# A change to a kernel

A Trainium2 kernel in raw Bass. Each change is traced through the code before it is run; then its result is given, and at the end why.

## The inputs

From the reference program:

~~~python
kernel_name = 'mk_adaln_d1_jaxref_r8_43ea11'
~~~

The reference program's inputs, by name, type and shape:

~~~text
L0_attn_x: float32 [4, 512, 256]
L0_attn_wq: float32 [256, 256]
L0_attn_wk: float32 [256, 64]
L0_attn_wv: float32 [256, 64]
L0_attn_wo: float32 [256, 256]
L0_ffn_gate_w: float32 [16, 256]
L0_ffn_expert_up_w: float32 [16, 352, 256]
L0_ffn_expert_down_w: float32 [16, 256, 176]
L0_ffn_shared_up_w: float32 [704, 256]
L0_ffn_shared_down_w: float32 [256, 352]
L0_c: float32 [4, 256]
L0_wmod: float32 [256, 1536]
~~~

## The kernel

This version passes the check below. Parts that the changes do not touch are left out, as marked.

~~~python
from contextlib import ExitStack
import numpy as np
import concourse.bass as bass
from concourse import mybir
P = 128
ALU = mybir.AluOpType
ACT = mybir.ActivationFunctionType
AX = mybir.AxisListType
F32 = mybir.dt.float32
I32 = mybir.dt.int32
U32 = mybir.dt.uint32
BF16 = mybir.dt.bfloat16
B, T, D = 4, 512, 256
NH, NKV, HD = 32, 8, 8
REP = NH // NKV
DC = D // P
QT = T // P
NT = B * QT
GH = NKV // 2
HH = NH // 2
E, I = 16, 176
G, TOPG, TOPK = 4, 2, 4
I1 = I - P
SCHUNKS = (P, P, 2 * I - 2 * P)
PARTS = 3
PR = PARTS * PARTS * HD
KR = PR + PARTS
EPS = 1e-5
NEG = -1e30
REGION = B * T + P
TILES = B * T * TOPK // P + E - 1
XT, YO = 8, 4
I2 = I // 2
ROW = D + 1 + E
DUMMY = E * REGION
ARENA = 40609
SCALE = float(HD) ** -0.5
SA, CA, GA, SB, CB, GB = (DC * n for n in range(6))
HALVES = 2 * B
GROUPS = [(q, kt) for q in range(QT) for kt in (q, *range(q))]
NG = len(GROUPS)
E_TOT = NG * GH
FIRST = {q: GROUPS.index((q, q)) for q in range(QT)}
S_HEADS = {0: 4, 1: 2, 2: 1, 3: 1}
S_PAIRS = {q: HH // (2 * S_HEADS[q]) for q in range(QT)}
S_BASE = {q: sum(S_PAIRS[k] for k in range(q)) for q in range(QT)}
S_TOT = sum(S_PAIRS.values())
WEIGH = {n: (1, n + 8) if n < 2 else (0, n - 2) for n in range(NG)}
LEAVE = {1: (1, 3), 2: (0, 0), 4: (0, 1), 7: (0, 2)}
SLOTS = 4
QBUF = 3
def adaln_block(nc, x, wq, wk, wv, wo, gate_t, up_t, down_t, shared_up_t, shared_down_t, c_t, wmod, out):
    q_parts = nc.dram_tensor("q_parts", (B, 2, PARTS, HD, HH * T), BF16, kind="Internal").ap()
    k_parts = nc.dram_tensor("k_parts", (B, PARTS, 2, HD, GH * T), BF16, kind="Internal").ap()
    mod_rows = nc.dram_tensor("mod_rows", (B, 4 * D), F32, kind="Internal").ap()
    x_rows = nc.dram_tensor("x_rows", (DUMMY + P, ROW), F32, kind="Internal").ap()
    y_sum = [nc.dram_tensor(f"y_sum{i}", (B * T + P, D), F32, kind="Internal").ap() for i in range(2)]
    y_values = nc.dram_tensor("y_values", (2, GH, REP, HD, T), F32, kind="Internal").ap()
    y_totals = nc.dram_tensor("y_totals", (2, GH * REP, T), F32, kind="Internal").ap()
    y_inverse = nc.dram_tensor("y_inverse", (2, GH * REP, T), F32, kind="Internal").ap()
    with ExitStack() as ctx:
        def sb(name, shape, dt=F32):
            return ctx.enter_context(nc.sbuf_tensor(name, shape, dt))
        def sem(name):
            return ctx.enter_context(nc.semaphore(name))
        bank = ctx.enter_context(nc.psum_tensor("bank", [P, 8, 512], F32))
        ident = sb("ident", [P, P])
        ident_bf = sb("ident_bf", [P, P], BF16)
        mask_qk = sb("mask_qk", [P, REP, P], BF16)
        earlier = sb("earlier", [P, E, E], BF16)
# ... lines 71 to 74 left out
        X = sb("X", [P, NT, D])
# ... lines 76 to 83 left out
        def region(start):
            place = [start]
            def take(*dims, dt=F32):
                n = int(np.prod(dims))
                words = n // 2 if dt == BF16 else n
                piece = arena[:, place[0]:place[0] + words]
                place[0] += words
                assert place[0] <= arena.shape[1]
                if dt != F32:
                    piece = piece.bitcast(dt)
                names = "abcd"[:len(dims)]
                return piece.rearrange(f"p ({' '.join(names)}) -> p {' '.join(names)}", **dict(zip(names, dims)))
            return take
        take = region(0)
        probs = take(SLOTS, GH, T)
        Q = [take(HH, T, dt=BF16) for i in range(QBUF)]
        K = [take(GH, T, dt=BF16) for i in (2, 0, 1)]
        K = [K[1], K[2], K[0]]
        take = region(23552)
# ... lines 103 to 106 left out
        V_AT, O_AT = 30369, 34465
        take = region(V_AT)
        V = take(NT, NKV, 32)
        O = [take(REP, T) for s in range(2)]
        Yp = [take(T) for k in range(2)]
        Y = [take(T) for s in range(2)]
        prod = Yp[0].rearrange("p (i d) -> p i d", i=2)
        negm = [sb(f"negm{s}", [P, QT, HH]) for s in range(2)]
# ... lines 115 to 118 left out
        nm_rows = [nm_row, nm_row2]
        take = region(0)
        wmod_sb = take(DC, 6 * D)
        parts = [take(3, PARTS, T, dt=BF16) for i in range(2)]
        take = region(26001)
        hT = [take(DC, T) for i in range(2)]
        res = take(3, T)
        wq_sb = take(DC, D)
        wk_sb = take(DC, NKV * HD)
        wv_sb = take(DC, NKV * HD)
        c_sb = take(DC, B)
        sc_sb = take(DC, B)
        take = region(O_AT)
        xn = take(QT, D)
        row_mod = take(4, D)
        row_abs = take(2, D)
        row_sgn = take(2, D)
        counts_i = take(3 * E + TOPK + 2 * TILES + 1).bitcast(I32)
        take = region(0)
        y_back = take(B, 2, QT, D)
        take = region(0)
# ... lines 140 to 142 left out
        take = region(V_AT)
# ... lines 144 to 182 left out
        q_out = [sem(f"q_out{i}") for i in range(2)]
# ... lines 184 to 192 left out
        def credit():
            given[0] += 1
            return credits[:, given[0]:given[0] + 1]
# ... lines 196 to 200 left out
        def above(eng, signal, count):
            if count > 0:
                eng.wait_ge(signal, count)
        def layer_norm(dve, b, to):
            for i in range(QT):
                st = nc.vector.bn_stats(ln_st[:, i, :], X[:, b * QT + i, :])
            st.then_inc(s["soft"], 1)
            dve.wait_ge(s["soft"], 3 * b + 1)
            for i in range(QT):
                ag = nc.vector.bn_aggr(ln_mv[:, i, :], ln_st[:, i, :])
            ag.then_inc(s["ln_stats"], 1)
            dve.wait_ge(s["ln_sdev"], b + 1)
            nc.vector.reciprocal(ln_rs[:, :], ln_sd[:, :]).then_inc(s["soft"], 2)
            dve.wait_ge(s["soft"], 3 * b + 3)
            above(dve, s["tr_done"], b)
            for i in range(QT):
                last = nc.vector.tensor_scalar(to(i), X[:, b * QT + i, :], ln_mv[:, i, 0:1], ln_rs[:, i:i + 1],
                                               ALU.subtract, ALU.mult)
            last.then_inc(s["xn_ready"], 1)
        MISC, OBANK = 7, 6
# ... lines 221 to 231 left out
        def pairs_after(q, slot):
            n = (q + 1) * GH
            return range(slot * S_PAIRS[q] // n, (slot + 1) * S_PAIRS[q] // n)
        def turn_banks(b):
            return ((0, 1), 2) if b == 0 else ((3, 4), 5) if b == 1 else ((7, 6), 7)
        def norm_start(dve, b0, b1):
            for t in range(b0 * QT, b1 * QT):
                last = nc.vector.bn_stats(norm_st[:, t, :], X[:, t, :])
            last.then_inc(s["norm_st"], 1)
            dve.wait_ge(s["norm_st"], 1 + (b0 > 0))
            for t in range(b0 * QT, b1 * QT):
                last = nc.vector.bn_aggr(norm_mv[:, t, :], norm_st[:, t, :])
            last.then_inc(s["norm_mv"], 1)
            dve.wait_ge(s["norm_mv"], 1 + (b0 > 0))
            for t in range(b0 * QT, b1 * QT):
                last = nc.vector.scalar_tensor_tensor(out=rows[:, t, 0:D], in0=X[:, t, :], scalar=norm_mv[:, t, 0:1],
                                                      in1=gate_bc[:, t // QT, 3, :], op0=ALU.subtract, op1=ALU.mult)
            last.then_inc(s["centred"], 1)
        def deviation2(act, b0, b1):
            act.wait_ge(s["norm_mv"], 1 + (b0 > 0))
            nc.scalar.activation(norm_sd[:, b0 * QT:b1 * QT], norm_mv[:, b0 * QT:b1 * QT, 1], ACT.Sqrt,
                                 bias=eps[:, :]).then_inc(s["ln_sdev"], 1)
# ... lines 254 to 264 left out
        PLACE = {}
        at_ = 0
# ... lines 267 to 274 left out
        with nc.Block() as block:
            @block.sync
            def _(sp):
                def load_x(b):
                    sp.dma_start(X[:, b * QT:b * QT + QT, :], x[b].rearrange("(t p) d -> p t d", p=P)).then_inc(x_in[b], 16)
                def store_parts(b):
                    i = b % 2
                    sp.wait_ge(s["low_done"], b + 1)
                    sp.dma_start(q_parts[b].rearrange("h j d (n t) -> (d n) (h j) t", n=HH),
                                 parts[i][:, 0:2, :, :].rearrange("p h j t -> p (h j) t")).then_inc(q_out[i], 16)
                    sp.dma_start(k_parts[b].rearrange("j h d (g t) -> (h d g) j t", g=GH),
                                 parts[i][0:64, 2, :, :]).then_inc(q_out[i], 16)
                def load_half(u):
                    b, h, i = u // 2, u % 2, u % QBUF
                    for n in range(PARTS):
                        rows_ = slice(PARTS * HD * n, PARTS * HD * n + PARTS * HD)
                        sp.dma_start(Q[i][rows_, :, :].rearrange("p n t -> p (n t)"),
                                     q_parts[b, h].rearrange("j d m -> (j d) m")).then_inc(q_in[i], 16)
                        sp.dma_start(K[i][rows_, :, :].rearrange("p g t -> p (g t)"),
                                     k_parts[b, n, h].unsqueeze(0).to_broadcast([PARTS, HD, GH * T])).then_inc(k_in[i], 16)
                def put_negm(u, q):
                    n = QT * u + q
                    sp.wait_ge(s["nm_split"], 4 * n + 4)
                    for j in range(PARTS):
                        sp.dma_start(Q[u % QBUF][PR + j:PR + j + 1, :, q * P:q * P + P],
                                     nm_parts[q % 2][:, j, :]).then_inc(nm_in[q % 2], 16)
# ... lines 301 to 334 left out
                sp.dma_start(wo_sb[:, :, :], wo.rearrange("(s p) n -> p s n", p=P)).then_inc(s["wo_in"], 16)
                sp.dma_start(gate_sb[:, :, :], gate_t.rearrange("(c p) e -> p c e", p=P)).then_inc(s["gate_in"], 16)
                store_parts(0)
                store_parts(1)
                sp.wait_ge(q_out[0], 32)
                sp.wait_ge(s["k_ones"], QBUF)
                load_half(0)
                load_half(1)
                store_parts(2)
                store_parts(3)
                sp.wait_ge(q_out[1], 32)
                load_half(2)
                sp.wait_ge(s["gate_rows"], 1)
                sp.dma_start(mod_rows, row_mod[0:B, :, :].rearrange("p m d -> p (m d)")).then_inc(s["gate_out"], 16)
                sp.wait_ge(s["gate_out"], 16)
                sp.dma_start(gate_bc[:, :, :, :].rearrange("p b m d -> p (b m d)"),
                             mod_rows.rearrange("b m -> (b m)").unsqueeze(0).to_broadcast([P, B * 4 * D])
                             ).then_inc(s["gate_bc"], 16)
                for q in range(QT - 1):
                    put_negm(0, q)
                sp.dma_start(ws_up, shared_up_t.rearrange("(c p) n -> p c n", p=P)).then_inc(s["ws_up_in"], 16)
                for k, w in enumerate(SCHUNKS):
                    sp.dma_start(ws_down[0:w, k, :], shared_down_t[k * P:k * P + w, :]).then_inc(s["ws_in"], 16)
# ... lines 358 to 400 left out
                def load(t):
                    row = sp.value_load(tile_row[0:1, t:t + 1], min_val=0, max_val=DUMMY)
                    sp.dma_start(xt[t % XT], x_rows[bass.ds(row, P), :]).then_inc(xt_in[t % XT], 16)
# ... lines 404 to 422 left out
            def _(pe):
                def turn_x(b):
                    pe.wait_ge(s["xn_ready"], b + 1)
                    above(pe, s["h_ready"], DC * b)
                    for c in range(DC):
                        for i in range(QT):
                            last = nc.tensor.transpose(bank[:, c, i * P:i * P + P], xn[:, i, c * P:c * P + P], ident[:, :])
                    last.then_inc(s["tr_done"], 1)
                def project_in(b):
                    q0 = 2 if b % 2 == 0 else 6
                    h_ = hT[b % 2]
                    pe.wait_ge(s["h_ready"], DC * b + DC)
                    if b == 1:
                        pe.wait_ge(s["mod_used"], 2)
                    above(pe, s["res1"], b - 1)
                    for m in range(2):
                        for c in range(DC):
                            last = nc.tensor.matmul(bank[:, q0 + m, :], wq_sb[:, c, m * P:m * P + P], h_[:, c, :],
                                                    start=(c == 0), stop=(c == DC - 1))
                    last.then_inc(s["qkv_done"], 1)
                    above(pe, s["v_done"], b)
                    for i in range(QT):
                        for c in range(DC):
                            last = nc.tensor.matmul(bank[:, 5, i * 64:i * 64 + 64], h_[:, c, i * P:i * P + P],
                                                    wv_sb[:, c, :], start=(c == 0), stop=(c == DC - 1),
                                                    skip_group_check=True)
                    last.then_inc(s["qkv_done"], 1)
                    above(pe, s["res1"], b)
                    for c in range(DC):
                        last = nc.tensor.matmul(bank[0:64, 4, :], wk_sb[:, c, :], h_[:, c, :],
                                                start=(c == 0), stop=(c == DC - 1))
                    last.then_inc(s["qkv_done"], 1)
                def gate_rows():
                    pe.wait_ge(s["wg_in"], 16)
                    for k in range(2):
                        for c in range(DC):
                            last = nc.tensor.matmul(bank[0:B, 6 + k, :], sc_sb[:, c, :],
                                                    wmod_sb[:, c, GA * P + 512 * k:GA * P + 512 * k + 512],
                                                    start=(c == 0), stop=(c == DC - 1))
                    last.then_inc(s["gate_mm"], 1)
                def scores_for_max(u, q, i):
                    b, h, k = u // 2, u % 2, u % QBUF
                    if (q, i) == (0, 0):
                        pe.wait_ge(q_in[k], 48 * (u // QBUF + 1))
                        pe.wait_ge(k_in[k], 48 * (u // QBUF + 1))
                    heads, n = S_HEADS[q], (q + 1) * P
                    pair = S_TOT * u + S_BASE[q] + i
                    buf = 2 * (pair % 2)
                    above(pe, s["s_free"], pair - 1)
                    for j in range(2):
                        for c in range(heads):
                            head = (2 * i + j) * heads + c
                            nc.tensor.matmul(bank[:, buf + j, c * n:c * n + n], Q[k][0:PR, head, q * P:q * P + P],
                                             K[k][0:PR, head // REP, 0:n], start=(c == 0), stop=False,
                                             skip_group_check=True)
                        view = bank[:, buf + j, 0:heads * n].rearrange("p (i n) -> p i n", i=heads)
                        last = nc.tensor.matmul(view[:, :, n - P:n], ident_bf[:, :], mask_qk[:, 0:heads, :],
                                                start=False, stop=True, skip_group_check=True)
                    last.then_inc(s["s_ready"], 1)
# ... lines 482 to 501 left out
                def turn_max(u, q):
                    use = misc_use["turn", u, q]
                    pe.wait_ge(s["s_free"], S_TOT * u + S_BASE[q] + S_PAIRS[q])
                    above(pe, s["misc_free"], use)
                    nc.tensor.transpose(bank[0:HH, MISC, 0:P], negm[u % 2][:, q, :], ident[:, :]).then_inc(s["misc_ready"], 1)
                def project(b, w):
                    use = misc_use["project", b, w]
                    pe.wait_ge(s["y_ready"], 2 * b + 2)
                    above(pe, s["misc_free"], use)
                    for i in range(2):
                        t = (2 * w + i) * P
                        for h in range(2):
                            last = nc.tensor.matmul(bank[:, MISC, i * D:i * D + D], Y[h][:, t:t + P], wo_sb[:, h, :],
                                                    start=(h == 0 and i == 0), stop=(h == 1), skip_group_check=True)
                    last.then_inc(s["misc_ready"], 1)
                def half(u):
                    for n, (q, kt) in enumerate(GROUPS):
                        for g in range(GH):
                            slot = GH * (n - FIRST[q]) + g
                            scores(u, n, g)
                            if g == 0:
                                back_, m = WEIGH[n]
                                if u - back_ >= 0:
                                    weigh_values(u - back_, m)
                            if u + 1 < HALVES:
                                for i in pairs_after(q, slot):
                                    scores_for_max(u + 1, q, i)
                            if (n, g) == (0, 2):
                                turn_max(u, QT - 1)
                            elif kt == q and g == 2 and u + 1 < HALVES:
                                turn_max(u + 1, q - 1)
                            if u % 2 == 0 and u > 0 and (n, g) in ((9, 1), (9, 3)):
                                project(u // 2 - 1, g // 2)
# ... lines 535 to 541 left out
                last.then_inc(s["mod_done"], 1)
                pe.wait_ge(s["const_done"], 1)
                turn_x(0)
                turn_x(1)
                pe.wait_ge(s["w_in"], 48)
                for b in range(B):
                    project_in(b)
                    if b + 2 < B:
                        turn_x(b + 2)
                pe.wait_ge(s["wo_in"], 16)
                pe.wait_ge(s["h_ready"], DC * B)
                pe.wait_ge(s["res1"], B)
                pe.wait_ge(s["v_done"], B)
                pe.wait_ge(s["consts"], 1)
                for q in range(QT):
                    for i in range(S_PAIRS[q]):
                        scores_for_max(0, q, i)
                    if q == 1:
                        gate_rows()
                        pe.wait_ge(s["gate_rows"], 1)
                    if q > 0:
                        turn_max(0, q - 1)
                for u in range(HALVES):
                    half(u)
                pe.wait_ge(s["s_free"], S_TOT * HALVES)
# ... lines 567 to 685 left out
                def expert_of(t):
                    return pe.value_load(tile_expert[0:1, t:t + 1], min_val=0, max_val=E - 1)
# ... lines 688 to 729 left out
            def _(act):
                def deviation(b):
                    act.wait_ge(s["ln_stats"], b + 1)
                    nc.scalar.activation(ln_sd[:, :], ln_mv[:, :, 1], ACT.Sqrt,
                                         bias=eps[:, :]).then_inc(s["ln_sdev"], 1)
                def modulate(b):
                    act.wait_ge(s["tr_done"], b + 1)
                    above(act, s["qkv_done"], 3 * (b - 1))
                    for c in range(DC):
                        nc.scalar.activation(hT[b % 2][:, c, :], bank[:, c, :], ACT.Identity,
                                             bias=mod[:, SA + c, b:b + 1],
                                             scale=mod[:, CA + c, b:b + 1]).then_inc(s["h_ready"], 1)
                act.wait_ge(s["c_in"], 16)
                nc.scalar.activation(sc_sb, c_sb, ACT.Silu).then_inc(s["silu_c"], 1)
                deviation(0)
                act.wait_ge(s["mod_used"], 2)
                modulate(0)
                deviation(1)
                modulate(1)
                deviation(2)
                for b in range(B):
                    mine = parts[b % 2]
                    q0 = 2 if b % 2 == 0 else 6
                    act.wait_ge(s["qkv_done"], 3 * b + 1)
                    if b >= 2:
                        act.wait_ge(q_out[b % 2], 32 * (b // 2))
                    nc.scalar.activation(mine[:, 0:2, 0, :], bank[:, q0:q0 + 2, :], ACT.Copy).then_inc(s["qkv_high"], 1)
                    act.wait_ge(s["qkv_done"], 3 * b + 2)
                    if b == 0:
                        act.wait_ge(s["v_ones"], 1)
                    nc.scalar.activation(V[:, b * QT:b * QT + QT, :, 0:HD],
                                         bank[:, 5, 0:QT * 64].rearrange("p (t g d) -> p t g d", t=QT, g=NKV),
                                         ACT.Copy).then_inc(s["v_done"], 1)
                    act.wait_ge(s["qkv_done"], 3 * b + 3)
                    nc.scalar.activation(mine[0:64, 2, 0, :], bank[0:64, 4, :], ACT.Copy).then_inc(s["qkv_high"], 1)
                    if b + 2 < B:
                        modulate(b + 2)
                    act.wait_ge(s["res1"], b + 1)
                    nc.scalar.activation(mine[:, 0:2, 1, :], res[:, 0:2, :], ACT.Copy).then_inc(s["mid_done"], 1)
                    nc.scalar.activation(mine[0:64, 2, 1, :], res[0:64, 2, :], ACT.Copy).then_inc(s["mid_done"], 1)
                    if b == 0:
                        deviation(3)
                def out_of_psum(u, q):
                    h = u % 2
                    cum = NG * u + FIRST[q] + q + 1
                    act.wait_ge(s["av_done"], cum)
                    if q == 0:
                        above(act, y_out[h], 128 * (u // 2))
                    if (u, q) == (0, 0):
                        act.wait_ge(s["counted"], 1)
                        act.wait_ge(s["gate_out"], 16)
                    nc.scalar.activation(O[h][:, :, q * P:q * P + P],
                                         bank[:, OBANK, :].rearrange("p (r t) -> p r t", r=REP),
                                         ACT.Copy).then_inc(s["o_free"], 1)
                def half(u):
                    for n, (q, kt) in enumerate(GROUPS):
                        group = NG * u + n
                        above(act, s["av_done"], group - SLOTS + 1)
                        for g in range(GH):
                            tile = E_TOT * u + GH * n + g
                            act.wait_ge(s["st_ready"], tile + 1)
                            nc.scalar.activation(probs[:, group % SLOTS, g, :], bank[:, 4 + tile % 2, :], ACT.Exp,
                                                 scale=SCALE).then_inc(s["st_free"], 1)
                            if g == 1 and n in LEAVE:
                                back_, left = LEAVE[n]
                                if u - back_ >= 0:
                                    out_of_psum(u - back_, left)
                        if u == HALVES - 1 and n == FIRST[QT - 1]:
                            deviation2(act, 0, B - 1)
                act.wait_ge(q_out[0], 64)
                act.wait_ge(q_out[1], 64)
                act.wait_ge(s["gate_mm"], 1)
                for u in range(HALVES):
                    half(u)
# ... lines 804 to 814 left out
                def exponential(m):
                    act.wait_ge(s["subtracted"], m + 1)
                    nc.scalar.activation(rt[:, 0], rt[:, 0], ACT.Exp).then_inc(s["exp_l"], 1)
# ... lines 818 to 880 left out
            def _(gp):
                n = [0]
                def step(ins):
                    n[0] += 1
                    ins.then_inc(s["pchain"], 1)
                    gp.wait_ge(s["pchain"], n[0])
                def low(b):
                    mid, low_ = parts[b % 2][:, :, 1, :], parts[b % 2][:, :, 2, :]
                    gp.wait_ge(s["mid_done"], 2 * b + 2)
                    nc.gpsimd.tensor_tensor(low_[:, 0:2], res[:, 0:2, :], mid[:, 0:2], ALU.subtract)
                    nc.gpsimd.tensor_tensor(low_[0:64, 2], res[0:64, 2, :], mid[0:64, 2],
                                            ALU.subtract).then_inc(s["low_done"], 1)
# ... lines 893 to 897 left out
                def split(u, q):
                    k = QT * u + q
                    row, to = nm_rows[q % 2], nm_parts[q % 2]
                    gp.wait_ge(s["misc_free"], misc_use["turn", u, q] + 1)
                    above(gp, nm_in[q % 2], 48 * (k // 2))
                    nc.gpsimd.tensor_copy(to[:, 0, :], row[:, :]).then_inc(s["nm_split"], 1)
                    gp.wait_ge(s["nm_split"], 4 * k + 1)
                    nc.gpsimd.tensor_tensor(nm_res[:, :], row[:, :], to[:, 0, :], ALU.subtract).then_inc(s["nm_split"], 1)
                    gp.wait_ge(s["nm_split"], 4 * k + 2)
                    nc.gpsimd.tensor_copy(to[:, 1, :], nm_res[:, :]).then_inc(s["nm_split"], 1)
                    gp.wait_ge(s["nm_split"], 4 * k + 3)
                    nc.gpsimd.tensor_tensor(to[:, 2, :], nm_res[:, :], to[:, 1, :], ALU.subtract).then_inc(s["nm_split"], 1)
                    gp.wait_ge(s["nm_split"], 4 * k + 4)
                step(nc.gpsimd.memset(ident[:, :], 0.0))
                nc.gpsimd.affine_select(out=ident[:, :], in_=ident[:, :], compare_op=ALU.not_equal, fill=1.0,
                                        base=0, pattern=[[-1, P]], channel_multiplier=1).then_inc(s["const_done"], 1)
                gp.wait_ge(s["xn_ready"], 1)
                nc.gpsimd.memset(V, 1.0).then_inc(s["v_ones"], 1)
                gp.wait_ge(s["v_ones"], 1)
                for i in range(QBUF):
                    nc.gpsimd.memset(K[i][64:96, :, :], 1.0).then_inc(s["k_ones"], 1)
                    gp.wait_ge(s["k_ones"], i + 1)
                low(0)
                gp.wait_ge(s["const_done"], 1)
                step(nc.gpsimd.tensor_copy(ident_bf[:, :], ident[:, :]))
                step(nc.gpsimd.memset(mask_qk[:, :, :], 0.0))
                nc.gpsimd.affine_select(out=mask_qk[:, :, :], in_=mask_qk[:, :, :], compare_op=ALU.is_ge,
                                        fill=NEG, base=0, pattern=[[0, REP], [-1, P]],
                                        channel_multiplier=1).then_inc(s["consts"], 1)
                for b in range(1, B):
                    low(b)
                step(nc.gpsimd.memset(before_bf[:, :], 1.0))
                step(nc.gpsimd.memset(ones_bf[:, :], 1.0))
                step(nc.gpsimd.memset(earlier[:, :, :], 1.0))
                step(nc.gpsimd.affine_select(out=before_bf[:, :], in_=before_bf[:, :], compare_op=ALU.is_gt,
                                             fill=0.0, base=0, pattern=[[1, P]], channel_multiplier=-1))
                step(nc.gpsimd.affine_select(out=earlier[:, :, :], in_=earlier[:, :, :], compare_op=ALU.is_gt,
                                             fill=0.0, base=0, pattern=[[1, E], [-1, E]], channel_multiplier=0))
                at_ = 0
                for step_, num, cm in ((REGION, E, 0), (P, E, 0), (P, NT, 1), (1, TOPK, 0), (1, TILES, 0),
                                       (P, TILES, 0), (0, 1, 1)):
                    step(nc.gpsimd.iota(counts_i[:, at_:at_ + num], [[step_, num]], 0, cm))
                    at_ += num
                nc.gpsimd.tensor_copy(counts[:, :], counts_i[:, :]).then_inc(s["counted"], 1)
                for q in range(QT - 1):
                    split(0, q)
                for u in range(HALVES):
                    for q in range(QT):
                        for g in range(GH):
# ... lines 947 to 980 left out
            def _(dve):
                def norm(b):
                    dve.wait_ge(x_in[b], 16)
                    layer_norm(dve, b, lambda i: xn[:, i, :])
                def residue(b):
                    q0 = 2 if b % 2 == 0 else 6
                    dve.wait_ge(s["qkv_high"], 2 * b + 2)
                    above(dve, s["low_done"], b)
                    mine = parts[b % 2]
                    nc.vector.tensor_tensor(res[:, 0:2, :], bank[:, q0:q0 + 2, :], mine[:, 0:2, 0, :], ALU.subtract)
                    nc.vector.tensor_tensor(res[0:64, 2, :], bank[0:64, 4, :], mine[0:64, 2, 0, :],
                                            ALU.subtract).then_inc(s["res1"], 1)
                def gate_rows():
                    dve.wait_ge(s["gate_mm"], 1)
                    gates = (bank[0:B, 6, 0:D], bank[0:B, 7, D:2 * D])
                    for k, g_ps in enumerate(gates):
                        nc.vector.tensor_scalar(row_sgn[0:B, k, :], g_ps, 0.0, 2.0, ALU.is_ge, ALU.mult)
                        last = nc.vector.tensor_scalar(row_abs[0:B, k, :], g_ps, -1.0, 0.25, ALU.mult, ALU.max)
                    link(dve, last)
                    for k, g_ps in enumerate(gates):
                        last = nc.vector.tensor_tensor(row_abs[0:B, k, :], g_ps, row_abs[0:B, k, :], ALU.max)
                    nc.vector.tensor_copy(row_mod[0:B, 2, :], bank[0:B, 6, D:2 * D])
                    link(dve, nc.vector.tensor_scalar(row_mod[0:B, 3, :], bank[0:B, 7, 0:D], 1.0, None, ALU.add))
                    nc.vector.scalar_tensor_tensor(out=row_mod[0:B, 0:2, :], in0=row_sgn[0:B], scalar=-1.0,
                                                   in1=row_abs[0:B], op0=ALU.add,
                                                   op1=ALU.mult).then_inc(s["gate_rows"], 1)
                def maxima(u, q, i):
                    heads, n = S_HEADS[q], (q + 1) * P
                    pair = S_TOT * u + S_BASE[q] + i
                    buf = 2 * (pair % 2)
                    dve.wait_ge(s["s_ready"], pair + 1)
                    view = bank[:, buf:buf + 2, 0:heads * n].rearrange("p j (i n) -> p j i n", i=heads)
                    to = negm[u % 2][:, q, 2 * i * heads:2 * i * heads + 2 * heads].rearrange("p (j i) -> p j i", j=2)
                    nc.vector.tensor_reduce(to, view, AX.X, ALU.max, negate=True).then_inc(s["s_free"], 1)
                def take_max(u, q):
                    k = QT * u + q
                    dve.wait_ge(s["misc_ready"], misc_use["turn", u, q] + 1)
                    above(dve, s["nm_split"], 4 * (k - 1))
                    nc.vector.tensor_copy(nm_rows[q % 2][:, :], bank[0:HH, MISC, 0:P]).then_inc(s["misc_free"], 1)
                def invert(u):
                    dve.wait_ge(t_in[u % 2], 16 * (u // 2 + 1))
                    nc.vector.reciprocal(inverse, totals).then_inc(s["inverted"], 1)
                def normalise(u):
                    dve.wait_ge(y_in[u % 2], 32 * (u // 2 + 1))
                    nc.vector.tensor_tensor(Y[u % 2][:, :], Yp[0][:, :], Yp[1][:, :], ALU.mult).then_inc(s["y_ready"], 1)
# ... lines 1026 to 1037 left out
                def half(u):
                    for n, (q, kt) in enumerate(GROUPS):
                        for g in range(GH):
                            slot = GH * (n - FIRST[q]) + g
                            if u + 1 < HALVES:
                                for i in pairs_after(q, slot):
                                    maxima(u + 1, q, i)
                            if (n, g) == (0, 2):
                                take_max(u, QT - 1)
                            elif kt == q and g == 2 and u + 1 < HALVES:
                                take_max(u + 1, q - 1)
                            if u > 0 and (n, g) == (5, 2):
                                invert(u - 1)
                            if u > 0 and (n, g) == (8, 2):
                                normalise(u - 1)
                            if u % 2 == 0 and u > 0 and (n, g) in ((9, 1), (9, 3)):
                                residual(u // 2 - 1, g // 2)
                            if u == HALVES - 1 and (n, g) == (1, 0):
                                dve.wait_ge(s["x2_ready"], 2 * (B - 1))
                                norm_start(dve, 0, B - 1)
# ... lines 1058 to 1060 left out
                mod_ps = bank[:, 7, 0:2 * DC * B].rearrange("p (m b) -> p m b", b=B)
                nc.vector.tensor_copy(mod[:, SA:SA + DC, :], mod_ps[:, SA:SA + DC, :]).then_inc(s["mod_used"], 1)
                nc.vector.tensor_scalar(mod[:, CA:CA + DC, :], mod_ps[:, CA:CA + DC, :], 1.0, None,
                                        ALU.add).then_inc(s["mod_used"], 1)
                norm(1)
                norm(2)
                residue(0)
                norm(3)
                for b in range(1, B):
                    residue(b)
                for q in range(QT):
                    for i in range(S_PAIRS[q]):
                        maxima(0, q, i)
                    if q == 1:
                        gate_rows()
                    if q > 0:
                        take_max(0, q - 1)
                for u in range(HALVES):
# ... lines 1079 to 1081 left out
                def step(ins):
                    count[0] += 1
                    ins.then_inc(s["route"], 1)
                    dve.wait_ge(s["route"], count[0])
                def over(a, k):
                    return a.unsqueeze(2).to_broadcast([P, QT, k])
# ... lines 1088 to 1238 left out
def kernel(L0_attn_x, L0_attn_wq, L0_attn_wk, L0_attn_wv, L0_attn_wo, L0_ffn_gate_w, L0_ffn_expert_up_w,
# ... lines 1240 to 1258 left out
    args = [nc.dram_tensor(k, v.shape, mybir.dt.from_np(v.dtype), kind="ExternalInput").ap() for k, v in arrays.items()]
    out = nc.dram_tensor("out", (B, T, D), F32, kind="ExternalOutput").ap()
# ... lines 1261 to 1264 left out
~~~

## The check

Each version is built for the chip and then run in the instruction-level simulator with its race detector on. The run must end, and the outputs must be finite and agree with the reference within bounds. A version can fail by a data race, a semaphore race, a deadlock, NaN or inf, wrong values, a read of memory that it has not written, or a refusal by the build. The simulator fills memory that was never written with NaN and refuses most reads of bytes that still belong to an earlier tile.

## Change 1, to the kernel above

~~~diff
--- before.py
+++ after.py
@@ -119,7 +119,7 @@
         nm_rows = [nm_row, nm_row2]
         take = region(0)
         wmod_sb = take(DC, 6 * D)
-        parts = [take(3, PARTS, T, dt=BF16) for i in range(2)]
+        parts = [region(at_)(3, PARTS, T, dt=BF16) for at_ in (16384, 23552)]
         take = region(26001)
         hT = [take(DC, T) for i in range(2)]
         res = take(3, T)
@@ -129,7 +129,7 @@
         c_sb = take(DC, B)
         sc_sb = take(DC, B)
         take = region(O_AT)
-        xn = take(QT, D)
+        xn = [take(QT, D) for i in range(2)]
         row_mod = take(4, D)
         row_abs = take(2, D)
         row_sgn = take(2, D)
@@ -212,7 +212,7 @@
             dve.wait_ge(s["ln_sdev"], b + 1)
             nc.vector.reciprocal(ln_rs[:, :], ln_sd[:, :]).then_inc(s["soft"], 2)
             dve.wait_ge(s["soft"], 3 * b + 3)
-            above(dve, s["tr_done"], b)
+            above(dve, s["tr_done"], b - 1)
             for i in range(QT):
                 last = nc.vector.tensor_scalar(to(i), X[:, b * QT + i, :], ln_mv[:, i, 0:1], ln_rs[:, i:i + 1],
                                                ALU.subtract, ALU.mult)
@@ -232,6 +232,10 @@
         def pairs_after(q, slot):
             n = (q + 1) * GH
             return range(slot * S_PAIRS[q] // n, (slot + 1) * S_PAIRS[q] // n)
+        def first_bank(u, pair):
+            return (6 if u == 0 else 2) * (pair % 2)
+        def max_place(u, q):
+            return bank[0:HH, 5, 2 * P:3 * P] if u == 0 and q < QT - 1 else bank[0:HH, MISC, 0:P]
         def turn_banks(b):
             return ((0, 1), 2) if b == 0 else ((3, 4), 5) if b == 1 else ((7, 6), 7)
         def norm_start(dve, b0, b1):
@@ -335,23 +339,25 @@
                 sp.dma_start(wo_sb[:, :, :], wo.rearrange("(s p) n -> p s n", p=P)).then_inc(s["wo_in"], 16)
                 sp.dma_start(gate_sb[:, :, :], gate_t.rearrange("(c p) e -> p c e", p=P)).then_inc(s["gate_in"], 16)
                 store_parts(0)
-                store_parts(1)
                 sp.wait_ge(q_out[0], 32)
                 sp.wait_ge(s["k_ones"], QBUF)
                 load_half(0)
                 load_half(1)
-                store_parts(2)
-                store_parts(3)
-                sp.wait_ge(q_out[1], 32)
-                load_half(2)
+                store_parts(1)
                 sp.wait_ge(s["gate_rows"], 1)
                 sp.dma_start(mod_rows, row_mod[0:B, :, :].rearrange("p m d -> p (m d)")).then_inc(s["gate_out"], 16)
+                put_negm(0, 0)
+                store_parts(2)
+                put_negm(0, 1)
+                store_parts(3)
+                put_negm(0, 2)
                 sp.wait_ge(s["gate_out"], 16)
                 sp.dma_start(gate_bc[:, :, :, :].rearrange("p b m d -> p (b m d)"),
                              mod_rows.rearrange("b m -> (b m)").unsqueeze(0).to_broadcast([P, B * 4 * D])
                              ).then_inc(s["gate_bc"], 16)
-                for q in range(QT - 1):
-                    put_negm(0, q)
+                for i in range(2):
+                    sp.wait_ge(q_out[i], 64)
+                load_half(2)
                 sp.dma_start(ws_up, shared_up_t.rearrange("(c p) n -> p c n", p=P)).then_inc(s["ws_up_in"], 16)
                 for k, w in enumerate(SCHUNKS):
                     sp.dma_start(ws_down[0:w, k, :], shared_down_t[k * P:k * P + w, :]).then_inc(s["ws_in"], 16)
@@ -426,32 +432,37 @@
                     above(pe, s["h_ready"], DC * b)
                     for c in range(DC):
                         for i in range(QT):
-                            last = nc.tensor.transpose(bank[:, c, i * P:i * P + P], xn[:, i, c * P:c * P + P], ident[:, :])
+                            last = nc.tensor.transpose(bank[:, c, i * P:i * P + P], xn[b % 2][:, i, c * P:c * P + P], ident[:, :])
                     last.then_inc(s["tr_done"], 1)
-                def project_in(b):
-                    q0 = 2 if b % 2 == 0 else 6
-                    h_ = hT[b % 2]
+                def project_k(b):
                     pe.wait_ge(s["h_ready"], DC * b + DC)
-                    if b == 1:
-                        pe.wait_ge(s["mod_used"], 2)
-                    above(pe, s["res1"], b - 1)
-                    for m in range(2):
-                        for c in range(DC):
-                            last = nc.tensor.matmul(bank[:, q0 + m, :], wq_sb[:, c, m * P:m * P + P], h_[:, c, :],
-                                                    start=(c == 0), stop=(c == DC - 1))
+                    above(pe, s["res1"], b)
+                    for c in range(DC):
+                        last = nc.tensor.matmul(bank[0:64, 4, :], wk_sb[:, c, :], hT[b % 2][:, c, :],
+                                                start=(c == 0), stop=(c == DC - 1))
                     last.then_inc(s["qkv_done"], 1)
+                def project_q(b, m):
+                    if m == 0:
+                        above(pe, s["res1"], b)
+                    for c in range(DC):
+                        last = nc.tensor.matmul(bank[:, 2 + m, :], wq_sb[:, c, m * P:m * P + P], hT[b % 2][:, c, :],
+                                                start=(c == 0), stop=(c == DC - 1))
+                    if m == 1:
+                        last.then_inc(s["qkv_done"], 1)
+                def project_v(b):
                     above(pe, s["v_done"], b)
+                    above(pe, s["misc_free"], b - 1)
                     for i in range(QT):
                         for c in range(DC):
-                            last = nc.tensor.matmul(bank[:, 5, i * 64:i * 64 + 64], h_[:, c, i * P:i * P + P],
+                            last = nc.tensor.matmul(bank[:, 5, i * 64:i * 64 + 64], hT[b % 2][:, c, i * P:i * P + P],
                                                     wv_sb[:, c, :], start=(c == 0), stop=(c == DC - 1),
                                                     skip_group_check=True)
                     last.then_inc(s["qkv_done"], 1)
-                    above(pe, s["res1"], b)
-                    for c in range(DC):
-                        last = nc.tensor.matmul(bank[0:64, 4, :], wk_sb[:, c, :], h_[:, c, :],
-                                                start=(c == 0), stop=(c == DC - 1))
-                    last.then_inc(s["qkv_done"], 1)
+                def project_in(b):
+                    project_k(b)
+                    project_q(b, 0)
+                    project_q(b, 1)
+                    project_v(b)
                 def gate_rows():
                     pe.wait_ge(s["wg_in"], 16)
                     for k in range(2):
@@ -467,7 +478,7 @@
                         pe.wait_ge(k_in[k], 48 * (u // QBUF + 1))
                     heads, n = S_HEADS[q], (q + 1) * P
                     pair = S_TOT * u + S_BASE[q] + i
-                    buf = 2 * (pair % 2)
+                    buf = first_bank(u, pair)
                     above(pe, s["s_free"], pair - 1)
                     for j in range(2):
                         for c in range(heads):
@@ -503,7 +514,9 @@
                     use = misc_use["turn", u, q]
                     pe.wait_ge(s["s_free"], S_TOT * u + S_BASE[q] + S_PAIRS[q])
                     above(pe, s["misc_free"], use)
-                    nc.tensor.transpose(bank[0:HH, MISC, 0:P], negm[u % 2][:, q, :], ident[:, :]).then_inc(s["misc_ready"], 1)
+                    if u == 0 and q < QT - 1:
+                        pe.wait_ge(s["v_done"], q + 2)
+                    nc.tensor.transpose(max_place(u, q), negm[u % 2][:, q, :], ident[:, :]).then_inc(s["misc_ready"], 1)
                 def project(b, w):
                     use = misc_use["project", b, w]
                     pe.wait_ge(s["y_ready"], 2 * b + 2)
@@ -542,25 +555,34 @@
                 last.then_inc(s["mod_done"], 1)
                 pe.wait_ge(s["const_done"], 1)
                 turn_x(0)
+                pe.wait_ge(s["w_in"], 48)
+                project_in(0)
                 turn_x(1)
-                pe.wait_ge(s["w_in"], 48)
-                for b in range(B):
-                    project_in(b)
-                    if b + 2 < B:
-                        turn_x(b + 2)
+                gate_rows()
+                project_in(1)
+                turn_x(2)
+                turn_x(3)
+                pe.wait_ge(s["consts"], 1)
+                pe.wait_ge(s["h_ready"], DC * B)
+                for q in range(QT):
+                    for i in range(S_PAIRS[q]):
+                        pair = S_BASE[q] + i
+                        if pair == 1:
+                            pe.wait_ge(s["gate_rows"], 1)
+                        scores_for_max(0, q, i)
+                        if pair in (2, 13):
+                            project_k(2 + pair // 13)
+                        elif pair in (4, 15):
+                            project_q(2 + pair // 15, 0)
+                        elif pair in (6, 17):
+                            project_q(2 + pair // 17, 1)
+                        elif pair in (8, 19):
+                            project_v(2 + pair // 19)
+                    if q > 0:
+                        turn_max(0, q - 1)
                 pe.wait_ge(s["wo_in"], 16)
-                pe.wait_ge(s["h_ready"], DC * B)
                 pe.wait_ge(s["res1"], B)
                 pe.wait_ge(s["v_done"], B)
-                pe.wait_ge(s["consts"], 1)
-                for q in range(QT):
-                    for i in range(S_PAIRS[q]):
-                        scores_for_max(0, q, i)
-                    if q == 1:
-                        gate_rows()
-                        pe.wait_ge(s["gate_rows"], 1)
-                    if q > 0:
-                        turn_max(0, q - 1)
                 for u in range(HALVES):
                     half(u)
                 pe.wait_ge(s["s_free"], S_TOT * HALVES)
@@ -741,34 +763,45 @@
                                              scale=mod[:, CA + c, b:b + 1]).then_inc(s["h_ready"], 1)
                 act.wait_ge(s["c_in"], 16)
                 nc.scalar.activation(sc_sb, c_sb, ACT.Silu).then_inc(s["silu_c"], 1)
-                deviation(0)
-                act.wait_ge(s["mod_used"], 2)
-                modulate(0)
-                deviation(1)
-                modulate(1)
-                deviation(2)
-                for b in range(B):
+                def copies_high(b):
                     mine = parts[b % 2]
-                    q0 = 2 if b % 2 == 0 else 6
                     act.wait_ge(s["qkv_done"], 3 * b + 1)
                     if b >= 2:
                         act.wait_ge(q_out[b % 2], 32 * (b // 2))
-                    nc.scalar.activation(mine[:, 0:2, 0, :], bank[:, q0:q0 + 2, :], ACT.Copy).then_inc(s["qkv_high"], 1)
+                    nc.scalar.activation(mine[0:64, 2, 0, :], bank[0:64, 4, :], ACT.Copy).then_inc(s["qkv_high"], 1)
                     act.wait_ge(s["qkv_done"], 3 * b + 2)
+                    nc.scalar.activation(mine[:, 0:2, 0, :], bank[:, 2:4, :], ACT.Copy).then_inc(s["qkv_high"], 1)
+                def copies_mid(b):
+                    mine = parts[b % 2]
+                    act.wait_ge(s["res1"], b + 1)
+                    nc.scalar.activation(mine[:, 0:2, 1, :], res[:, 0:2, :], ACT.Copy).then_inc(s["mid_done"], 1)
+                    nc.scalar.activation(mine[0:64, 2, 1, :], res[0:64, 2, :], ACT.Copy).then_inc(s["mid_done"], 1)
+                def values(b):
+                    act.wait_ge(s["qkv_done"], 3 * b + 3)
                     if b == 0:
                         act.wait_ge(s["v_ones"], 1)
                     nc.scalar.activation(V[:, b * QT:b * QT + QT, :, 0:HD],
                                          bank[:, 5, 0:QT * 64].rearrange("p (t g d) -> p t g d", t=QT, g=NKV),
                                          ACT.Copy).then_inc(s["v_done"], 1)
-                    act.wait_ge(s["qkv_done"], 3 * b + 3)
-                    nc.scalar.activation(mine[0:64, 2, 0, :], bank[0:64, 4, :], ACT.Copy).then_inc(s["qkv_high"], 1)
-                    if b + 2 < B:
-                        modulate(b + 2)
-                    act.wait_ge(s["res1"], b + 1)
-                    nc.scalar.activation(mine[:, 0:2, 1, :], res[:, 0:2, :], ACT.Copy).then_inc(s["mid_done"], 1)
-                    nc.scalar.activation(mine[0:64, 2, 1, :], res[0:64, 2, :], ACT.Copy).then_inc(s["mid_done"], 1)
-                    if b == 0:
-                        deviation(3)
+                deviation(0)
+                act.wait_ge(s["mod_used"], 2)
+                modulate(0)
+                deviation(1)
+                copies_high(0)
+                copies_mid(0)
+                values(0)
+                modulate(1)
+                deviation(2)
+                deviation(3)
+                copies_high(1)
+                copies_mid(1)
+                values(1)
+                modulate(2)
+                modulate(3)
+                for b in range(2, B):
+                    copies_high(b)
+                    copies_mid(b)
+                    values(b)
                 def out_of_psum(u, q):
                     h = u % 2
                     cum = NG * u + FIRST[q] + q + 1
@@ -796,8 +829,6 @@
                                     out_of_psum(u - back_, left)
                         if u == HALVES - 1 and n == FIRST[QT - 1]:
                             deviation2(act, 0, B - 1)
-                act.wait_ge(q_out[0], 64)
-                act.wait_ge(q_out[1], 64)
                 act.wait_ge(s["gate_mm"], 1)
                 for u in range(HALVES):
                     half(u)
@@ -911,21 +942,19 @@
                 step(nc.gpsimd.memset(ident[:, :], 0.0))
                 nc.gpsimd.affine_select(out=ident[:, :], in_=ident[:, :], compare_op=ALU.not_equal, fill=1.0,
                                         base=0, pattern=[[-1, P]], channel_multiplier=1).then_inc(s["const_done"], 1)
+                gp.wait_ge(s["const_done"], 1)
+                for i in range(QBUF):
+                    above(gp, s["k_ones"], i)
+                    nc.gpsimd.memset(K[i][64:96, :, :], 1.0).then_inc(s["k_ones"], 1)
+                gp.wait_ge(s["k_ones"], QBUF)
                 gp.wait_ge(s["xn_ready"], 1)
                 nc.gpsimd.memset(V, 1.0).then_inc(s["v_ones"], 1)
-                gp.wait_ge(s["v_ones"], 1)
-                for i in range(QBUF):
-                    nc.gpsimd.memset(K[i][64:96, :, :], 1.0).then_inc(s["k_ones"], 1)
-                    gp.wait_ge(s["k_ones"], i + 1)
-                low(0)
-                gp.wait_ge(s["const_done"], 1)
                 step(nc.gpsimd.tensor_copy(ident_bf[:, :], ident[:, :]))
                 step(nc.gpsimd.memset(mask_qk[:, :, :], 0.0))
                 nc.gpsimd.affine_select(out=mask_qk[:, :, :], in_=mask_qk[:, :, :], compare_op=ALU.is_ge,
                                         fill=NEG, base=0, pattern=[[0, REP], [-1, P]],
                                         channel_multiplier=1).then_inc(s["consts"], 1)
-                for b in range(1, B):
-                    low(b)
+                low(0)
                 step(nc.gpsimd.memset(before_bf[:, :], 1.0))
                 step(nc.gpsimd.memset(ones_bf[:, :], 1.0))
                 step(nc.gpsimd.memset(earlier[:, :, :], 1.0))
@@ -933,14 +962,18 @@
                                              fill=0.0, base=0, pattern=[[1, P]], channel_multiplier=-1))
                 step(nc.gpsimd.affine_select(out=earlier[:, :, :], in_=earlier[:, :, :], compare_op=ALU.is_gt,
                                              fill=0.0, base=0, pattern=[[1, E], [-1, E]], channel_multiplier=0))
+                low(1)
                 at_ = 0
                 for step_, num, cm in ((REGION, E, 0), (P, E, 0), (P, NT, 1), (1, TOPK, 0), (1, TILES, 0),
                                        (P, TILES, 0), (0, 1, 1)):
                     step(nc.gpsimd.iota(counts_i[:, at_:at_ + num], [[step_, num]], 0, cm))
                     at_ += num
                 nc.gpsimd.tensor_copy(counts[:, :], counts_i[:, :]).then_inc(s["counted"], 1)
-                for q in range(QT - 1):
-                    split(0, q)
+                split(0, 0)
+                low(2)
+                split(0, 1)
+                low(3)
+                split(0, 2)
                 for u in range(HALVES):
                     for q in range(QT):
                         for g in range(GH):
@@ -981,13 +1014,12 @@
             def _(dve):
                 def norm(b):
                     dve.wait_ge(x_in[b], 16)
-                    layer_norm(dve, b, lambda i: xn[:, i, :])
+                    layer_norm(dve, b, lambda i: xn[b % 2][:, i, :])
                 def residue(b):
-                    q0 = 2 if b % 2 == 0 else 6
                     dve.wait_ge(s["qkv_high"], 2 * b + 2)
                     above(dve, s["low_done"], b)
                     mine = parts[b % 2]
-                    nc.vector.tensor_tensor(res[:, 0:2, :], bank[:, q0:q0 + 2, :], mine[:, 0:2, 0, :], ALU.subtract)
+                    nc.vector.tensor_tensor(res[:, 0:2, :], bank[:, 2:4, :], mine[:, 0:2, 0, :], ALU.subtract)
                     nc.vector.tensor_tensor(res[0:64, 2, :], bank[0:64, 4, :], mine[0:64, 2, 0, :],
                                             ALU.subtract).then_inc(s["res1"], 1)
                 def gate_rows():
@@ -1007,7 +1039,7 @@
                 def maxima(u, q, i):
                     heads, n = S_HEADS[q], (q + 1) * P
                     pair = S_TOT * u + S_BASE[q] + i
-                    buf = 2 * (pair % 2)
+                    buf = first_bank(u, pair)
                     dve.wait_ge(s["s_ready"], pair + 1)
                     view = bank[:, buf:buf + 2, 0:heads * n].rearrange("p j (i n) -> p j i n", i=heads)
                     to = negm[u % 2][:, q, 2 * i * heads:2 * i * heads + 2 * heads].rearrange("p (j i) -> p j i", j=2)
@@ -1016,7 +1048,7 @@
                     k = QT * u + q
                     dve.wait_ge(s["misc_ready"], misc_use["turn", u, q] + 1)
                     above(dve, s["nm_split"], 4 * (k - 1))
-                    nc.vector.tensor_copy(nm_rows[q % 2][:, :], bank[0:HH, MISC, 0:P]).then_inc(s["misc_free"], 1)
+                    nc.vector.tensor_copy(nm_rows[q % 2][:, :], max_place(u, q)).then_inc(s["misc_free"], 1)
                 def invert(u):
                     dve.wait_ge(t_in[u % 2], 16 * (u // 2 + 1))
                     nc.vector.reciprocal(inverse, totals).then_inc(s["inverted"], 1)
@@ -1063,16 +1095,17 @@
                 nc.vector.tensor_scalar(mod[:, CA:CA + DC, :], mod_ps[:, CA:CA + DC, :], 1.0, None,
                                         ALU.add).then_inc(s["mod_used"], 1)
                 norm(1)
+                residue(0)
                 norm(2)
-                residue(0)
                 norm(3)
-                for b in range(1, B):
-                    residue(b)
+                gate_rows()
+                residue(1)
                 for q in range(QT):
                     for i in range(S_PAIRS[q]):
+                        pair = S_BASE[q] + i
                         maxima(0, q, i)
-                    if q == 1:
-                        gate_rows()
+                        if pair in (9, 20):
+                            residue(2 + pair // 20)
                     if q > 0:
                         take_max(0, q - 1)
                 for u in range(HALVES):
~~~

### Trace

1. The diff, in order.
- `parts` moves to arena words 16384 and 23552.
- `xn` becomes two buffers, so `row_mod`, `row_abs`, `row_sgn` and `counts_i` move up by 1024 words. `layer_norm` waits `tr_done` b-1.
- `first_bank` gives half 0 banks 0-1 and 6-7. `max_place` puts turns (0,0..2) in bank 5, columns 256:384.
- Sync: stores, `put_negm`, `gate_bc` and `load_half(2)` are reordered.
- PE: `project_in` is split into K, Q, V; Q always uses banks 2-3. `turn_max` gains a `v_done` wait. Projections 2 and 3 are interleaved with pairs 2..19.
- ACT: copies are regrouped, and the two `q_out` waits before `half` go.
- GpSimd: `k_ones`, `low` and `split` are reordered.
- DVE: `residue`, `gate_rows`, `maxima` and `take_max` follow.

2. Arena. `parts` takes 3\*3\*512/2 = 2304 words each: 16384..18688 and 23552..25856. `probs` is 0..8192, Q[0] 8192, Q[1] 12288, Q[2] 16384..20480, and the K buffers fill 20480..23552. `parts[0]` lies in Q[2]. `load_half(2)` now follows `sp.wait_ge(q_out[i], 64)` for both i, so the stores have landed. The removed ACT waits protected `probs` over the old `parts` at 3072..7680; of the tenants used before it, `probs` now overlaps only `wmod_sb` (0..3072), covered by `act.wait_ge(s["gate_mm"], 1)`. The tenants of `region(23552)` are left out; the printed `ws_up` and `ws_down` loads come after the `q_out` waits in any case.

3. O_AT = 34465. `xn` ends at 36513, `row_mod` at 37537, `row_abs` at 38049, `row_sgn` at 38561, `counts_i` (211 words) at 38772. O[0] is 34465..36513, O[1] ends at 38561, Yp[0] starts there. `out_of_psum(0, 0)` waits `counted` 1 and `gate_out` 16 before the first O write, and O[1] is written later on ACT. Yp[0] holds values that pass through O first, although the fetch lines are left out. The overlap is ordered by that chain.

4. Norm loop. norm(0) and norm(1) use xn[0] and xn[1] with waits of -1 and 0. norm(2) waits `tr_done` 1 and norm(3) waits 2, which frees the matching buffer. `soft` runs 3b+1 and 3b+3 as before.

5. Could the early sequence deadlock? PE: `turn_x(0)`, `project_in(0)`, `turn_x(1)`, `gate_rows`, `project_in(1)`. ACT passes `deviation(1)` after `modulate(0)`, so norm(1) ends; `copies_high(0)` gives `qkv_high` 2, `residue(0)` gives `res1` 1, then `copies_mid(0)`, `values(0)`, `modulate(1)`. norm(2) and norm(3) meet `deviation(2)` and `deviation(3)`. DVE `gate_rows` needs `gate_mm` 1, already issued by PE. `residue(1)` needs `low_done` 1, and `low(0)` has `mid_done` 2. `turn_x(3)` needs `h_ready` 6 from `modulate(2)`. No cycle appears.

6. Removed `mod_used` wait. `mod_ps` is bank 7, which `gate_rows` now overwrites first. PE already waited `h_ready` 2 in `project_k(0)`, and ACT's `modulate(0)` follows `act.wait_ge(s["mod_used"], 2)`. The order holds transitively.

7. Pairs of half 0. S_PAIRS = 2, 4, 8, 8; bases 0, 2, 6, 14; total 22. Pair 0 uses banks 0-1 after `h_ready` 8. Pair 1 uses 6-7 after `gate_rows` 1. Pair 21 is odd, banks 6-7; `turn_max(0, 3)` in bank 7 waits `s_free` 22, and `weigh_values(0, 0)` comes later at n=2. Half 1 starts with pair 22 on banks 0-1 (`s_free` 21) and pair 23 on 2-3 after `res1` 4.

8. Interleaved projections. `project_k(2)` after pair 2 needs `res1` 2. DVE runs `residue(2)` after pair 9, needing `qkv_high` 6 and `low_done` 2, both reachable while PE can go to pair 10. `project_k(3)` after pair 13 needs `res1` 3. `residue(3)` after pair 20 needs `low_done` 3; GpSimd reaches `low(2)` after `split(0, 0)`. `copies_high(3)` waits `q_out[1]` 32, given by `store_parts(1)`, issued before any `put_negm`. `split(0, 2)` waits `nm_in[0]` 48 from `put_negm(0, 0)`, also issued. No hang.

9. Bank 5 during the prologue. Turn (0,0) waits `v_done` 2, so `values(1)` has read. `project_v(2)` waits `misc_free` 1, so `take_max(0, 0)` has read. Turn (0,1) waits `v_done` 3, `project_v(3)` waits `misc_free` 2, turn (0,2) waits `v_done` 4. Each writer is ordered against the preceding reader so far.

10. Who writes bank 5 after turn (0,2)? `turn_max(0, 2)` is PE's last act of the pair loop. DVE reads it with `nc.vector.tensor_copy(nm_rows[q % 2][:, :], max_place(u, q))`, incrementing `misc_free` to 3. PE goes on with `wo_in`, `res1` 4 and `v_done` 4, then `half(0)`. ACT reads scores from `bank[:, 4 + tile % 2, :]`, so tile 1, `scores(0, 0, 1)`, fills bank 5. `res1` 4 comes from `residue(3)`, which precedes `maxima` of pair 21 and `take_max(0, 2)` on DVE, so it proves nothing about that read. `v_done` 4 was already required by the turn itself.

11. Does another wait cover it? The next printed `misc_free` wait of 3 is in `turn_max(0, 3)` at `(n, g) == (0, 2)`, after `scores(u, n, g)` for g = 0, 1 and 2. `pairs_after(0, 0)` is empty, so no `s_free` wait falls between tiles 0 and 1. Tile 1 is the first scores use of bank 5, so no earlier exponential has to release it. The body of `scores` is left out. Data need for q=0 is `put_negm(0, 0)`, whose completion follows only `take_max(0, 0)`; the third turn is not needed there. Before the change this turn was in bank 7, so an unchanged `scores` had no reason to wait for it.

12. The consequence. PE may write bank 5, partitions 0-31 included, while DVE reads columns 256:384 of rows 0-31. The Trainium skill's PSUM page says a TensorE write and a VectorE read in one bank and quadrant at once collide, and are not arbitrated. Here the bytes overlap as well, so the maxima of q=2 could be overwritten before they are copied.

13. Weighing. The left-out tenants of `region(23552)` and the left-out fetch lines aside, storage moves and the wait cycle close on printed lines. The one open access found there is `take_max(0, 2)` in bank 5 against the first odd scores tile, with no printed edge between them. An unseen wait inside `scores` could close it, which keeps some doubt. The forecast is a data race, met at the start of half 0.

Verdict before the run: it fails with a data race (chance of passing: 30 in 100).

### Result

The version failed with a data race.

~~~text
PsumBankConflict: PSUM bank conflict (core 0): DVE READ(bank) and the earlier PE WRITE(bank) both use PSUM bank 5, partitions 0-31, and nothing orders them: the earlier instruction is PE instruction #213 and engine DVE is only synchronized with PE instructions through #211.
Prior Instruction I-1986 :  PE Matmult out=[dt.float32@bank_set+2560:[[4096, 128], [1, 512]]] in=[dt.bfloat16@arena_set+18432:[[81218, 75], [512, 4], [1, 128]], dt.bfloat16@arena_set+43520:[[81218, 75], [1, 128]]] start_tensor_calc=True stop_tensor_calc=True tile_size=(128, 128) tile_position=(0, 0)  update:S[st_ready]++1
Current Instruction I-11503 : DVE TensorCopy wait:S[nm_split]>=4 out=[dt.float32@nm_row_set:[[128, 16], [1, 128]]] in=[dt.float32@bank_set+2816:[[4096, 16], [1, 128]]]  update:S[misc_free]++1
~~~

## Trying a fix

Steps 10 to 12 found this fault. PE #213 is the g = 1 scores tile, bank 5 (2560 = 5*512); DVE I-11503 is `take_max(0, 2)` at 2816, column 256, identified by `nm_split` 4. PE must await that turn's `misc_free`; `project_v` already does so for turns 0 and 1.

~~~diff
--- before.py
+++ after.py
@@ -584,4 +584,5 @@
                 pe.wait_ge(s["res1"], B)
                 pe.wait_ge(s["v_done"], B)
+                pe.wait_ge(s["misc_free"], misc_use["turn", 0, QT - 2] + 1)
                 for u in range(HALVES):
                     half(u)
~~~

The new wait is met only after `take_max(0, 2)` has read bank 5, and PE reaches `half(0)` only after it. `take_max(0, 2)` needs pairs and a turn already issued, plus `nm_split` 4, so no cycle arises. The count has the form used in `split`. The remaining doubt is a hidden second fault, chiefly a left-out tenant of `region(23552)`, such as possibly `gate_bc`, over the moved `parts`. Chance of passing: 80 in 100.

The patched version passed the check.

The run confirms that the single wait removes the conflict and that the storage moves and reordered waits pass with it; the patched version was not run on a chip. The patch cures the fault, since `take_max(0, 2)` signals only after its read. It holds PE before `half(0)`, so even tile 0 in bank 4 can no longer overlap that copy. The feared tenant of `region(23552)`, a guess at left-out lines, caused no failure. The value of `misc_use["turn", 0, QT - 2]` also rests on left-out lines; the order it gives follows because `split` uses the same count to await the same turn.

## Why change 1 failed

The deciding rule is the Trainium skill's PSUM page: a PE write and a DVE read in one bank and quadrant must be ordered, because hardware does not arbitrate. Before the change the turn used bank 7, away from `bank[:, 4 + tile % 2, :]`, and `turn_max(0, 3)` waited `misc_free` before reusing it. On a chip, overlap gives `PSUM_COLLISION` and wrong reads. A write landing first destroys the maxima even without overlap. The failing version was not run on a chip.

The trace in hindsight. The forecast was right. Steps 10 and 11 decided it, by following bank 5 past the last prologue turn to tile 1 and finding no `misc_free` wait before it. One detail is false: step 12 has DVE read rows 0-31, but `max_place` gives `bank[0:HH, ...]` with HH = 16, so it reads rows 0-15; they lie in the quadrant of partitions 0-31, so the conflict stands. The recounts hold: 22 pairs, pair 21 on banks 6-7, `counts_i` of 211 words ending at 38772, `pairs_after(0, 0)` empty.

Step 11 rested on the left-out body of `scores`, arguing that its data need ends at `put_negm(0, 0)`. The message settles that doubt: no wait there orders the write after the read. The storage moves and the reordered waits of steps 2 to 9 are also borne out in the simulator, since the patched version keeps them and adds one wait.

To carry over. When a scratch result moves to another PSUM bank, follow that bank to its next writer after the last use, in the following phase too, and, where that write is on another engine and in the same quadrant, find a wait before it that implies the read has ended: on the reader's own signal, on the signal of a later compute instruction or drain of the in-order reading engine, or on a signal that was itself given after such a wait. A wait on the earlier producer or on an earlier step of the reading engine does not by itself order it.
